# A change to a kernel

A Trainium2 kernel in raw Bass. Each change is traced through the code before it is run; then its result is given, and at the end why.

## The inputs

From the reference program:

~~~python
kernel_name = 'mk_conv_attn_hybrid_d4_conv_nchw512_r4_70652c'
~~~

The reference program's inputs, by name, type and shape:

~~~text
x: float32 [16, 128, 28, 28]
L0_conv_first_factor: float32 [32, 128]
L0_conv_core_tensor: float32 [32, 32, 3, 3]
L0_conv_last_factor: float32 [128, 32]
L0_conv_bias: float32 [128]
L1_conv_w_sieve1: float32 [128, 128]
L1_conv_w_sieve2: float32 [128, 128]
L1_conv_w_source: float32 [128, 128]
L1_conv_w_lin: float32 [128, 128]
L2_attn_Wq: float32 [128, 128]
L2_attn_Wk: float32 [128, 128]
L2_attn_Wv: float32 [128, 128]
L2_attn_Wo: float32 [128, 128]
L2_ffn_Ws: float32 [128, 8]
L2_ffn_bs: float32 [8]
L2_ffn_W1: float32 [8, 128, 512]
L2_ffn_b1: float32 [8, 512]
L2_ffn_W2: float32 [8, 512, 128]
L2_ffn_b2: float32 [8, 128]
L3_attn_w_qkv: float32 [128, 384]
L3_attn_b_qkv: float32 [384]
L3_attn_w_out: float32 [128, 128]
L3_attn_b_out: float32 [128]
L3_ffn_gate_weight: float32 [16, 128]
L3_ffn_w1: float32 [16, 512, 128]
L3_ffn_w2: float32 [16, 128, 512]
~~~

## The kernel

This version passes the check below. Parts that the changes do not touch are left out, as marked.

~~~python
import numpy as np
import concourse.bass as bass
from concourse import mybir
from contextlib import ExitStack
fp32 = mybir.dt.float32
bf16 = mybir.dt.bfloat16
i32 = mybir.dt.int32
ALU = mybir.AluOpType
ACT = mybir.ActivationFunctionType
AX = mybir.AxisListType
P = 128
B = 16
HW = 28
S = HW * HW
# ... lines 15 to 20 left out
        self.eng, self.sem, self.first, self.per_turn, self.n = eng, sem, first, per_turn, 0
    def link(self, ins):
        self.n += 1
        ins.then_inc(self.sem, 1)
        self.eng.wait_ge(self.sem, self.first + self.n)
    def done(self):
        assert self.n == self.per_turn, (self.n, self.per_turn)
class Mem:
# ... lines 29 to 31 left out
    def sb(self, name, shape, dt=fp32):
        return self.stack.enter_context(self.nc.sbuf_tensor(f"{self.stage}_{name}", shape, dt))
    def ps(self, name, shape, dt=fp32):
        return self.stack.enter_context(self.nc.psum_tensor(f"{self.stage}_{name}", shape, dt))
    def sem(self, name):
        self.sems.append(self.nc.alloc_semaphore(f"{self.stage}_{name}"))
        return self.sems[-1]
# ... lines 39 to 42 left out
def conv_stage(nc, a, R):
# ... lines 44 to 46 left out
    with ExitStack() as stack:
        m = Mem(nc, stack, "conv")
        ft3 = m.sb("ft3", [P, KW, RQ])
        core = m.sb("core", [RQ, KW, KW * RQ])
# ... lines 51 to 111 left out
        def run(eng, turn):
            turn(0, None, None)
            turn(1, 0, None)
            with eng.Fori(0, PAIRS - 1) as i:
                for j in range(2):
                    turn(2 * i + j + 2, 2 * i + j + 1, 2 * i + j)
            turn(None, B - 1, B - 2)
            turn(None, None, B - 1)
# ... lines 120 to 258 left out
MROWS = 3
# ... lines 260 to 264 left out
SEG = 256
# ... lines 266 to 268 left out
def checkerboard(t, dst_t):
    pairs = [(t[:, 0:SEG], dst_t[:, 0:SEG])]
# ... lines 271 to 277 left out
def attn_inputs(nc, a, R, qd, kd, vd, names, dilated):
    heads, dim = (D_HEADS, D_DIM) if dilated else (A_HEADS, A_DIM)
    chunks = D_CHUNKS if dilated else [(c * P, P) for c in range(S // P)]
    with ExitStack() as stack:
# ... lines 282 to 331 left out
        def run(eng, norm, project):
            norm(0, True)
            with eng.Fori(0, PAIRS - 1) as i:
                for j in two:
                    project(2 * i + j, i, j, lambda: norm(2 * i + j + 1, False))
            project(B - 2, PAIRS - 1, 0, lambda: norm(B - 1, False))
            project(B - 1, PAIRS - 1, 1, lambda: None)
# ... lines 339 to 531 left out
class Turn:
    def __init__(self, e, lo=None, half=None):
        self.e, self.lo, self.half = e, e if lo is None else lo, e // 2 if half is None else half
    @staticmethod
    def looped(i, c):
        return Turn(2 * i + c, c, i + c // 2)
    def plus(self, n):
        return Turn(self.e + n, self.lo + n, self.half + (self.lo + n) // 2 - self.lo // 2)
    @property
    def side(self):
        return self.lo % 2
    def wait(self, eng, sem, f):
        if f(self.lo) > 0:
            eng.wait_ge(sem, f(self.e))
class Pipeline:
    def __init__(self, steps, rotate, images, older=False):
        self.images = images
# ... lines 549 to 556 left out
        self.first = [0, count(self.of[-1])]
        self.first.append(self.first[1] + count(self.of[0]))
        self.first.append(self.first[2] + count(self.of.get(1, self.of["mid"])))
        self.per_turn = count(self.of["mid"])
    def base(self, lo, e):
# ... lines 562 to 565 left out
        return self.first[3] + self.per_turn * (e - 2) if lo < self.images else self.base(2, e - 1) + sum(
            x[0] in self.rotate for x in self.of[self.images - 1])
    def turn(self, t):
        out, n = [], 0
        for x in self.of.get(t.lo, self.of["mid"]):
            if x[0] in self.rotate:
                out.append((x, self.base(t.lo, t.e) + n, (self.base(t.lo, t.lo) + n) % 2, self.base(t.lo, t.lo) + n))
                n += 1
# ... lines 574 to 589 stand in the diff
TOK = 112
NCH = S // TOK
FF = 512
class Experts:
    def __init__(self, experts, picks):
# ... lines 595 to 598 left out
        self.rows = self.n * REGION + self.spare * TILE
GELU = Experts(8, 1)
SILU = Experts(16, 2)
NEWTON = 3
class Links(Chain):
    def link(self, ins):
        self.n += 1
        ins.then_inc(self.sem, 1)
    def ready(self):
        if self.n:
            self.eng.wait_ge(self.sem, self.first + self.n)
class Router:
    def __init__(self, nc, m, a, R, ex, weight, bias, xs, keep, ident=None):
        self.nc, self.a, self.R, self.ex, self.xs = nc, a, R, ex, xs
        self.weight, self.bias = weight, bias
        E, K = ex.n, ex.picks
        self.place, self.region = keep["place"], keep["region"]
        self.posa, self.gates, self.gates_t = keep.get("posa"), keep.get("gates"), keep.get("gates_t")
# ... lines 617 to 620 left out
        self.before = m.sb("r_before", [TOK, P], bf16)
        self.ones = m.sb("r_ones", [TOK, P], bf16)
        self.rev = m.sb("r_rev", [P, E])
        if K == 1:
# ... lines 625 to 633 stand in the diff
        self.lg = m.sb("r_lg", [TOK, NCH, E])
        self.eq = m.sb("r_eq", [TOK, NCH, E])
        self.sc = m.sb("r_sc", [TOK, NCH, E])
        self.oh = m.sb("r_oh", [TOK, K, NCH, E])
        self.ohb = m.sb("r_ohb", [TOK, NCH, E], bf16)
        self.slot = m.sb("r_slot", [TOK, NCH, E])
# ... lines 640 to 650 left out
        self.den = m.sb("r_den", [TOK, NCH])
        if K == 2:
            self.w1 = m.sb("r_w1", [TOK, NCH])
# ... lines 654 to 666 stand in the diff
        self.s_xt = m.sem("r_rows_ready")
        self.s_oh = m.sem("r_picks_ready")
# ... lines 669 to 688 left out
    def sp_setup(self, sp):
        E = self.ex.n
        loads = [(self.center[:], self.a["center"]), (self.w[:], self.a[self.weight]), (self.xc[:, 0, :], self.a["before"]),
                 (self.rev[:], self.a[f"rev{E}"]), (self.place[0][:], self.a[f"region{E}"])]
        if self.ex.picks == 1:
# ... lines 694 to 712 stand in the diff
    def dve_setup(self, dve):
        dve.wait_ge(self.s_w, self.WEIGHTS)
# ... lines 715 to 720 left out
    def dve_rows(self, dve, im, rot):
        nc, E = self.nc, self.ex.n
        im.wait(dve, self.s_xt, lambda e: e)
        im.wait(dve, self.s_cs, lambda e: self.PLACE_LINKS * e)
# ... lines 725 to 736 left out
    def dve_picks(self, dve, im):
        nc, E, K = self.nc, self.ex.n, self.ex.picks
        ch = Links(dve, self.s_ch, self.PICK_LINKS * im.e, self.PICK_LINKS)
        lg, oh = self.lg, self.oh
# ... lines 741 to 749 left out
        if K == 1:
# ... lines 751 to 754 left out
            ch.link(nc.vector.tensor_tensor(lg[:], self.eq[:], self.each(self.lbias), ALU.add))
        else:
            ch.ready()
# ... lines 758 to 764 stand in the diff
            ch.ready()
            ch.link(nc.vector.tensor_tensor(self.eq[:], src[:], self.over(self.top[:, k, :]), ALU.is_equal))
# ... lines 767 to 771 left out
            ch.link(nc.vector.tensor_reduce(self.best[:], self.sc[:], AX.X, ALU.max))
            yield
            ch.ready()
            ch.link(nc.vector.tensor_tensor(oh[:, k], self.sc[:], self.over(self.best[:]), ALU.is_equal))
# ... lines 776 to 782 stand in the diff
            nc.vector.tensor_copy(self.ohb[:], oh[:, 0]).then_inc(self.s_oh, 1)
            nc.vector.tensor_tensor(self.df[:], lg[:], self.over(self.top[:, 0, :]), ALU.subtract).then_inc(self.s_df, 1)
        else:
            nc.vector.tensor_tensor(self.ohb[:], oh[:, 0], oh[:, 1], ALU.add).then_inc(self.s_oh, 1)
# ... lines 787 to 790 left out
        ch = Links(dve, self.s_cs, self.PLACE_LINKS * im.e, self.PLACE_LINKS)
# ... lines 792 to 819 left out
        nc, E = self.nc, self.ex.n
# ... lines 821 to 832 left out
        nc, E = self.nc, self.ex.n
# ... lines 834 to 854 left out
    def dve_gates(self, dve, im, ch):
# ... lines 856 to 874 left out
        ch.link(nc.vector.tensor_tensor(self.eq[:], self.oh[:, 0], self.over(self.w1[:]), ALU.mult))
        yield
        ch.ready()
        ch.link(nc.vector.tensor_tensor(self.sc[:], self.oh[:, 1], self.over(self.w2[:]), ALU.mult))
# ... lines 879 to 881 left out
    def pe_gate(self, pe, im, rot):
        pe.wait_ge(self.s_gate, im.e + 1)
        for c in range(NCH):
# ... lines 885 to 900 stand in the diff
        self.nc.gpsimd.memset(self.hold[:], 0.0).then_inc(self.s_hold, 1)
    def pool_scatter(self, pool, im, n):
# ... lines 903 to 908 left out
        pool.indirect_dma_start(self.xs, bass.IndirectOffsetOnAxis(ap=self.posi[im.side][:, k, c:c + 1], axis=0),
# ... lines 910 to 913 left out
def route_tail(nc, a, ex, xs, table, keep, stage, early, s_early, positions=None, counts=None):
    E, K, NT = ex.n, ex.picks, ex.tiles
# ... lines 916 to 918 left out
    with ExitStack() as stack:
# ... lines 920 to 942 left out
        pt = m.ps("turned", [P, BANK])
# ... lines 944 to 951 left out
        with nc.Block() as block:
            @block.sync
            def _(sp):
# ... lines 955 to 962 left out
                for e in range(E):
                    row = sp.value_load(fill[0:1, e:e + 1], min_val=0, max_val=E * REGION - TILE)
                    sp.dma_start(xs[bass.ds(row, TILE), :], zrow[:]).then_inc(s_zero, 16)
# ... lines 966 to 1015 left out
def attention(nc, a, R, qd, kd, vd):
    HEADS4 = 4
    FULL = S // P
    LEFT = S - 32
    UI = 4 * (FULL * HEADS4 + 1)
    PH = UI // 4
    BPH = FULL + 1
    BUN = 4 * BPH
    NP = 20
# ... lines 1025 to 1066 left out
    pipe = Pipeline(steps, ("max", "turn", "compact", "den", "add"), B)
    def image_of(t, x):
        late = (x[0] == "weigh" and weigh_after(x[1]) >= UI) or x == ("take", 3) or x[0] in ("compact", "den", "add")
        return t.plus(-1) if late else t
    with ExitStack() as stack:
# ... lines 1072 to 1080 left out
        pick = m.sb("pick", [P, 16], bf16)
# ... lines 1082 to 1102 left out
        rot = [m.ps(f"rot{b}", [P, 2, BANK]) for b in two]
# ... lines 1104 to 1109 left out
        s_free = m.sem("rot_free")
# ... lines 1111 to 1125 left out
        with nc.Block() as block:
            @block.sync
            def _(sp):
                def load(img, g):
# ... lines 1130 to 1133 left out
                def load_v(img):
                    sp.dma_start(v[img.side][:, :, :].rearrange("k c n -> k (c n)"),
                                 vd[0][bass.ds(img.e, 1), :, :].rearrange("b k n -> (b k) n")).then_inc(s_vl[img.side], 16)
# ... lines 1137 to 1142 left out
                def do(t):
                    nxt = t.plus(1)
                    if t.lo < 0:
                        load_v(nxt)
                    for (x, pos, b, lo) in pipe.turn(t):
                        if x == ("load", 0) and t.lo < B - 1:
                            t.wait(sp, s_o, lambda e: 4 * e)
                            load_v(nxt)
                        if x[0] == "turn":
                            g = x[1]
                            img = nxt if g == 0 else t
                            sp.wait_ge(s_free, pos + 1)
                            for r in range(MROWS):
                                sp.dma_start(q[img.side][g][QROWS + r:QROWS + r + 1, :, :],
                                             mt[g][4 * r:4 * r + 4, :]).then_inc(s_mr[g], 16)
                        if x[0] == "load" and t.lo < B - 2:
# ... lines 1159 to 1165 stand in the diff
                nc.gpsimd.memset(zero[:], 0.0).then_inc(s_zero, 1)
                pool.wait_ge(s_zero, 1)
                pool.wait_ge(s_w, WEIGHTS)
                def do(t):
                    for (x, pos, b, lo) in pipe.turn(t):
                        im = image_of(t, x)
                        if x[0] == "max" and x[1] in (GM - 1, NMX - 1):
                            g = x[1] // GM
                            pool.wait_ge(s_free, pos + 1)
                            ch = Chain(pool, s_ch, 8 * (t.e + 1) + 4 * g, 4)
                            ch.link(nc.gpsimd.tensor_tensor(mx[:, g, FULL, :], mxl[:, g:g + 1].broadcast_to([P, HEADS4]), own[:], ALU.mult))
                            ch.link(nc.gpsimd.tensor_tensor(neg_rest[:, 0], zero[:], mx[:, g], ALU.subtract))
                            ch.link(nc.gpsimd.tensor_tensor(mp[g][:, :, 0, :], neg_rest[:, 0], zero[:], ALU.add))
                            ch.link(nc.gpsimd.tensor_tensor(neg_rest[:, 1], neg_rest[:, 0], mp[g][:, :, 0, :], ALU.subtract))
                            ch.done()
                            nc.gpsimd.tensor_tensor(mp[g][:, :, 1, :], neg_rest[:, 1], zero[:], ALU.add).then_inc(s_mp, 1)
                            pool.wait_ge(s_mp, 4 * (t.e + 1) + 2 * g + 1)
                            nc.gpsimd.tensor_tensor(mp[g][:, :, 2, :], neg_rest[:, 1], mp[g][:, :, 1, :], ALU.subtract).then_inc(s_mp, 1)
                        if x == ("take", 3):
                            pool.wait_ge(s_o, 4 * im.e + 4)
                            im.wait(pool, s_oc, lambda e: e)
                            for g in two:
                                nc.gpsimd.tensor_tensor(o_part[:, g, :], o[g][:], side_of[:, g:g + 1].broadcast_to([P, S]), ALU.mult).then_inc(s_op, 1)
                            pool.wait_ge(s_op, 2 * im.e + 2)
                            nc.gpsimd.tensor_tensor(o_both[:], o_part[:, 0, :], o_part[:, 1, :], ALU.add).then_inc(s_oc, 1)
                pipe.run(pool, do)
            @block.tensor
            def _(pe):
                def do(t):
                    nxt = t.plus(1)
                    for (x, pos, b, lo) in pipe.turn(t):
                        im = image_of(t, x)
                        if lo is not None and lo >= 2:
                            pe.wait_ge(s_free, pos - 1)
                        if x[0] == "score":
# ... lines 1201 to 1206 left out
                            t.wait(pe, s_ex, lambda e: UI * e + bank_left_by(t.side, n) + 1)
# ... lines 1208 to 1230 left out
                        if x[0] == "turn":
# ... lines 1232 to 1235 left out
                            rows = rot[b][0:MROWS * 4, 0, 0:FULL * P // 2].bitcast(bf16)
                            for c in range(FULL):
                                nc.tensor.transpose(rows[:, c * P:(c + 1) * P], mp[g][:, c, :, :].rearrange("k p h -> k (p h)"), ident[:])
                            nc.tensor.matmul(rot[b][0:MROWS * 4, 1, 0:16], mp[g][:, FULL, :, :].rearrange("k p h -> k (p h)"), pick[:], start=True, stop=True).then_inc(s_fill, 1)
                        if x[0] == "weigh":
# ... lines 1241 to 1245 left out
                            if c == 0:
                                t.wait(pe, s_o, lambda e: 4 * e + n // BPH)
# ... lines 1248 to 1259 left out
                        if x[0] == "den":
                            pe.wait_ge(s_free, pos_rec + 1)
# ... lines 1262 to 1265 left out
                        if x[0] == "add":
                            pe.wait_ge(s_free, pos_on + 1)
# ... lines 1268 to 1272 left out
            def _(act):
                def do(t):
                    for (x, pos, b, lo) in pipe.turn(t):
                        im = image_of(t, x)
                        if x[0] == "score":
                            n = x[1]
                            last = (n - NP) // PH * BPH + (n - NP) % PH // HEADS4
                            if (n - NP) % PH % HEADS4 == 0:
                                t.wait(act, s_av, lambda e: BUN * e + last + 1)
                            act.wait_ge(s_sc, UI * t.e + n + 1)
                            nc.scalar.activation(e_[:, n % NP, :], sbank[(n + t.side) % 3][:, 0:HS], ACT.Exp, scale=A_DIM ** -0.5).then_inc(s_ex, 1)
                        if x[0] == "take":
                            ph = x[1]
                            act.wait_ge(s_av, BUN * im.e + BPH * (ph + 1))
                            if ph == 0:
                                im.wait(act, s_oc, lambda e: e)
                            nc.scalar.activation(o[ph // 2][:, ph % 2 * HS:(ph % 2 + 1) * HS], acc[:, 0:HS], ACT.Copy).then_inc(s_o, 1)
# ... lines 1290 to 1298 left out
            def _(dve):
# ... lines 1300 to 1303 left out
                def do(t):
                    nxt, prv = t.plus(1), t.plus(-1)
                    for (x, pos, b, lo) in pipe.turn(t):
                        if x == ("turn", 0):
                            nxt.wait(dve, s_mr[0], lambda e: 16 * MROWS * e)
                        if x == ("turn", 1):
                            t.wait(dve, s_mr[1], lambda e: 16 * MROWS * e)
                        if lo is not None:
                            dve.wait_ge(s_fill, pos + 1)
                        if x[0] == "max":
                            g, i = divmod(x[1], GM)
                            into = mx[:, g, i // HEADS4, i % HEADS4:i % HEADS4 + 1] if i < GM - 1 else mxl[:, g:g + 1]
                            nc.vector.tensor_reduce(into, rot[b][:, :, 0:HS], AX.XY, ALU.max).then_inc(s_free, 1)
                        if x[0] == "turn":
                            nc.vector.tensor_copy(mt[x[1]][:, 0:FULL * P], rot[b][0:MROWS * 4, 0, 0:FULL * P // 2].bitcast(bf16))
                            nc.vector.tensor_copy(mt[x[1]][:, FULL * P:S], rot[b][0:MROWS * 4, 1, 0:16]).then_inc(s_free, 1)
                        if x[0] == "compact":
                            nc.vector.reciprocal(rec[:], rot[b][:, 0, 0:BLK]).then_inc(s_free, 1)
                        if x[0] == "den":
                            dve.wait_ge(s_oc, prv.e + 1)
                            nc.vector.tensor_tensor(halves(on[:]), rot[b][:, :, 0:HS], halves(o_both[:]), ALU.mult).then_inc(s_free, 1)
                        if x[0] == "add":
                            r = halves(R[:, prv.e, :])
                            nc.vector.tensor_tensor(r, rot[b][:, :, 0:HS], r, ALU.add).then_inc(s_free, 1)
                pipe.run(dve, do)
OWN = 2 * SEG + 16
def dilated_inputs(nc, a, R, qd, kd, vd):
    with ExitStack() as stack:
# ... lines 1332 to 1373 left out
        def run(eng, norm, project):
            norm(0, True)
            with eng.Fori(0, PAIRS - 1) as i:
                for j in two:
                    project(2 * i + j, i, j, lambda: norm(2 * i + j + 1, False))
            project(B - 2, PAIRS - 1, 0, lambda: norm(B - 1, False))
            project(B - 1, PAIRS - 1, 1, lambda: None)
        with nc.Block() as block:
            @block.sync
            def _(sp):
# ... lines 1384 to 1390 left out
                with sp.Fori(0, PAIRS) as i:
                    for j in two:
# ... lines 1393 to 1400 left out
                        sp.dma_start(vd[1][bass.ds(img, 1), :, :].rearrange("b k n -> (b k) n"), v16[j][:]).then_inc(s_stored[j], 16)
# ... lines 1402 to 1540 left out
def dilated_attention(nc, a, R, qd, kd, vd, xs, keep):
    NP = 16
# ... lines 1543 to 1552 left out
    def steps(finish, exps, maxima, older):
        out = []
        def score(n):
            if exps:
                out.append(("score", n))
            for gr in range(GROUPS):
                if (exps and 8 * gr + 10 == n) or (finish and 8 * gr + 10 - D_UN == n):
                    out.append(("weigh", gr))
                if (exps and 8 * gr + 13 == n) or (finish and 8 * gr + 13 - D_UN == n):
                    out.append(("take", gr))
        for h in range(D_HEADS):
            score(2 * h)
            if maxima:
                out.append(("max", h))
            score(2 * h + 1)
            if maxima and h == 9:
# ... lines 1569 to 1593 stand in the diff
    with ExitStack() as stack:
        m = Mem(nc, stack, "dil")
        two = range(2)
# ... lines 1597 to 1606 left out
        mask_max = m.sb("mask_max", [16, 256])
        mask_exp = m.sb("mask_exp", [16, 256])
        q = [[m.sb(f"q{s}{g}", [D_KR, 8, OWN], bf16) for g in two] for s in two]
        k_ = [[m.sb(f"k{s}{g}", [D_KR, 8, OWN], bf16) for g in two] for s in two]
        v = [m.sb(f"v{s}", [P, 4, D_HEADS * (D_DIM + 1)]) for s in two]
        v16 = [m.sb(f"v16_{s}", [P, V16]) for s in two]
# ... lines 1613 to 1618 stand in the diff
        neg16 = m.sb("neg16", [16, 2, D_HEADS])
        zero = m.sb("zero", [P, 4, 8])
        mp = [m.sb(f"mp{b}", [P, 4, MROWS, 8], bf16) for b in two]
# ... lines 1622 to 1633 left out
        rot = [m.ps(f"rot{b}", [P, 2, BANK]) for b in two]
# ... lines 1635 to 1643 left out
        s_free = m.sem("rot_free")
        s_sc = m.sem("scores_ready")
        s_ex = m.sem("exps_ready")
        s_e16 = m.sem("exps16_ready")
        s_mx16 = m.sem("mx16_ready")
# ... lines 1649 to 1657 left out
        router = Router(nc, m, a, R, SILU, "L3_router", None, xs, keep, ident32)
        WEIGHTS = 16 * 9
        with nc.Block() as block:
            @block.sync
            def _(sp):
                def load(img, g):
# ... lines 1664 to 1667 left out
                def load_v(img):
                    sp.dma_start(v[img.side][:, :, :].rearrange("k c n -> k (c n)"),
                                 vd[0][bass.ds(img.e, 1), :, :].rearrange("b k n -> (b k) n")).then_inc(s_vl[img.side], 16)
                    sp.dma_start(v16[img.side][0:16, :], vd[1][bass.ds(img.e, 1), :, :].rearrange("b k n -> (b k) n")).then_inc(s_vl[img.side], 16)
                sp.wait_ge(s_zp, 1)
                sp.wait_ge(s_z, 1)
                load(Turn(0), 0)
                load(Turn(0), 1)
                for dst, name in ((wo, "L3_wo"), (b_out, "L3_bo"), (den_c, "L3_den_c"), (den_b, "L3_den_b"), (side_of, "L3_side"), (ones16, "L3_ones16"),
                                  (ident32, "ident"), (mask_max, "mask_max"), (mask_exp, "mask_exp")):
                    sp.dma_start(dst[:], a[name]).then_inc(s_w, 16)
                load(Turn(1), 0)
                load(Turn(1), 1)
                router.sp_setup(sp)
                def do(t):
                    nxt = t.plus(1)
                    if t.lo < 0:
                        load_v(nxt)
                    for (x, pos, b, lo) in pipe.turn(t):
                        if x == ("load", 0) and t.lo < B - 1:
# ... lines 1688 to 1699 stand in the diff
                            g = x[1]
                            img = nxt if g == 0 else t
                            sp.wait_ge(s_free, pos + 1)
                            for r in range(MROWS):
                                sp.dma_start(q[img.side][g][QROWS + r:QROWS + r + 1, :, :], mt[g][8 * r:8 * r + 8, :]).then_inc(s_mr[g], 16)
                        if x[0] == "load" and t.lo < B - 2:
                            g = x[1]
# ... lines 1707 to 1713 stand in the diff
                for g in two:
                    nc.gpsimd.memset(k_[1][g][0:QROWS, :, :].bitcast(fp32), 0.0)
# ... lines 1716 to 1718 left out
                router.pool_setup(pool)
                pool.wait_ge(s_zp, 1)
                pool.wait_ge(s_w, WEIGHTS)
                def do(t):
                    n = 6 * (t.e + 1)
                    for (x, pos, b, lo) in pipe.turn(t):
                        im = image_of(t, x)
# ... lines 1726 to 1734 left out
                        if x[0] == "max" and x[1] in (7, 15):
                            g = x[1] // 8
                            pool.wait_ge(s_free, pos + 1)
# ... lines 1738 to 1742 left out
                        if x[0] == "scatter":
                            router.pool_scatter(pool, im, x[1])
                        if x[0] == "max16":
                            pool.wait_ge(s_mx16, t.e + 2)
                            split(0, mx16[:, :].rearrange("k (g h) -> k g h", g=2), lambda r: neg16[:, r, :].rearrange("k (g h) -> k g h", g=2), lambda p: mp16[0:16, :, p, :], zero[0:16, 0:2, :])
                        if x[0] == "take":
                            gr = x[1]
                            pool.wait_ge(s_o, 4 * im.e + gr + 1)
                            if gr == 0:
                                im.wait(pool, s_oc, lambda e: 3 * e)
                            if gr >= 2:
                                pool.wait_ge(s_oc, 3 * im.e + gr - 1)
                            nc.gpsimd.tensor_tensor(o_part[:, gr % 2, :], o[gr][:], side_of[:, gr:gr + 1].broadcast_to([P, BANK]), ALU.mult).then_inc(s_op, 1)
                            if gr >= 1:
# ... lines 1757 to 1763 stand in the diff
                def do(t):
                    nxt = t.plus(1)
                    for (x, pos, b, lo) in pipe.turn(t):
                        im = image_of(t, x)
                        if lo is not None and lo >= 2:
                            pe.wait_ge(s_free, pos - 1)
                        if x[0] == "score":
# ... lines 1771 to 1777 left out
                            t.wait(pe, s_ex, lambda e: D_UN * e + bank_left_by(k) + 1)
# ... lines 1779 to 1799 left out
                        if x[0] == "turn":
# ... lines 1801 to 1804 left out
                            rows = rot[b][0:MROWS * 8, 0, 0:SEG].bitcast(bf16)
# ... lines 1806 to 1808 left out
                        if x[0] == "weigh":
# ... lines 1810 to 1813 left out
                            im.wait(pe, s_o, lambda e: 4 * e + gr)
# ... lines 1815 to 1828 left out
                        if x[0] == "den":
                            pe.wait_ge(s_free, pos_rec + 1)
# ... lines 1831 to 1834 left out
                        if x[0] == "score16":
# ... lines 1836 to 1840 left out
                        if x[0] == "weigh16":
                            pe.wait_ge(s_e16, t.e + 1)
                            for part in two:
                                for gr in range(GROUPS):
                                    for j in range(4):
                                        h = 4 * gr + j
                                        lhs = v16[t.side][:, 32 * h:32 * h + 32] if part == 0 else ones16[:, gr, :]
                                        ins = nc.tensor.matmul(rot[b][32 * j:32 * j + 32, 0, 16 * part:16 * part + 16], lhs,
# ... lines 1849 to 1867 stand in the diff
                    pos16 = None
                    for (x, pos, b, lo) in pipe.turn(t):
                        im = image_of(t, x)
                        if x[0] == "score":
                            k = x[1]
                            if k % 8 == 0:
                                t.wait(act, s_av, lambda e: 4 * e + k // 8 - 1)
                            act.wait_ge(s_sc, D_UN * t.e + k + 1)
                            nc.scalar.activation(e_[:, k % NP, :], sbank[k % 3][:], ACT.Exp, scale=D_DIM ** -0.5).then_inc(s_ex, 1)
                        if x[0] == "soft":
                            router.act_soft(act, im)
                        if x[0] == "score16":
                            pos16 = pos
                        if x[0] == "exp16":
                            act.wait_ge(s_free, pos16 + 1)
                            t.wait(act, s_on16, lambda e: e)
                            nc.scalar.activation(e16[0:16, :], sm[:], ACT.Exp, scale=D_DIM ** -0.5).then_inc(s_e16, 1)
                        if x[0] == "take":
                            gr = x[1]
                            act.wait_ge(s_av, 4 * im.e + gr + 1)
                            if gr == 0:
                                im.wait(act, s_oc, lambda e: 3 * e)
                            nc.scalar.activation(o[gr][:], acc[:], ACT.Copy).then_inc(s_o, 1)
                act.wait_ge(s_z, 1)
                for s in two:
                    for g in two:
# ... lines 1894 to 1900 stand in the diff
                    nc.vector.memset(k_[0][g][0:QROWS, :, :].bitcast(fp32), 0.0)
                    nc.vector.memset(q[0][g][0:QROWS, :, :].bitcast(fp32), 0.0)
# ... lines 1903 to 1909 left out
                router.dve_setup(dve)
                def do(t):
                    nxt, prv = t.plus(1), t.plus(-1)
                    for (x, pos, b, lo) in pipe.turn(t):
                        if x[0] == "rows":
                            router.dve_router(dve, prv, rot[b])
                        if lo is not None:
                            if x[0] == "turn":
                                (nxt if x[1] == 0 else t).wait(dve, s_mr[x[1]], lambda e: 16 * MROWS * e)
                            dve.wait_ge(s_fill, pos + 1)
# ... lines 1920 to 1929 stand in the diff
                        if x[0] == "compact":
                            nc.vector.reciprocal(rec[:], rot[b][:, 0, 0:P]).then_inc(s_free, 1)
                        if x[0] == "den":
                            dve.wait_ge(s_oc, 3 * prv.e + 3)
                            nc.vector.tensor_tensor(on[:], rot[b][:, 0, :], o_sum[0][:], ALU.mult).then_inc(s_free, 1)
                        if x[0] == "score16":
                            nc.vector.tensor_tensor(sm[:], rot[b][0:16, 0, 0:256], mask_exp[:], ALU.add).then_inc(s_free, 1)
                        if x[0] == "weigh16":
# ... lines 1938 to 1941 left out
                            nc.vector.tensor_tensor(on16[:], rot[b][:, 0, 0:16], rec16[:], ALU.mult).then_inc(s_free, 1)
                            dve.wait_ge(s_free, pos + 1)
# ... lines 1944 to 1950 stand in the diff
                        if x[0] == "rows":
                            router.dve_rows(dve, prv, rot[b]).then_inc(s_free, 1)
                            pos_rows, picks = pos, router.dve_picks(dve, prv)
                        if x[0] == "pick":
                            if x[1] == router.ROOT:
                                dve.wait_ge(s_free, pos_rows + 1)
                            next(picks)
                        if x[0] == "ranks":
                            router.dve_ranks(dve, image_of(t, x), rot[b]).then_inc(s_free, 1)
                            pos_ranks, places = pos, router.dve_places(dve, image_of(t, x))
                        if x[0] == "place":
                            if x[1] == 0:
                                dve.wait_ge(s_free, pos_ranks + 1)
# ... lines 1964 to 1970 stand in the diff
        m = Mem(nc, stack, stage)
        two = range(2)
# ... lines 1973 to 1975 left out
        router = m.sb("router", [P, E])
        ident = m.sb("ident", [P, P])
        before32 = m.sb("before32", [TOK, P])
        before = m.sb("before", [TOK, P], bf16)
# ... lines 1980 to 1994 left out
        lg = [m.sb(f"lg{j}", [TOK, NCH, E]) for j in two]
# ... lines 1996 to 1999 left out
        oh = [m.sb(f"oh{j}", [TOK, K, NCH, E]) for j in two]
        ohb = [m.sb(f"ohb{j}", [TOK, NCH, E], bf16) for j in two]
        lg2 = m.sb("lg2", [TOK, NCH, E])
        df = [m.sb(f"df{j}", [TOK, NCH, E if K == 1 else 1]) for j in two]
        dfe = [m.sb(f"dfe{j}", [TOK, NCH, E if K == 1 else 1]) for j in two]
        den = m.sb("den", [TOK, NCH])
# ... lines 2006 to 2010 left out
        slot = m.sb("slot", [TOK, NCH, E])
        pick = m.sb("pick", [TOK, NCH, E])
# ... lines 2013 to 2036 left out
        pt = m.ps("turned", [P, 2, BANK])
# ... lines 2038 to 2069 left out
        def run(eng, norm, assign):
            norm(0, True)
            with eng.Fori(0, PAIRS - 1) as i:
                for j in two:
                    assign(2 * i + j, j, lambda: norm(2 * i + j + 1, False))
            assign(B - 2, 0, lambda: norm(B - 1, False))
            assign(B - 1, 1, lambda: None)
        with nc.Block() as block:
            @block.sync
            def _(sp):
# ... lines 2080 to 2098 left out
                for e in range(E):
                    row = sp.value_load(fill[0:1, e:e + 1], min_val=0, max_val=E * REGION - TILE)
                    sp.dma_start(xs[bass.ds(row, TILE), :], zrow[:]).then_inc(s_zero, 16)
# ... lines 2102 to 2206 left out
            def _(dve):
# ... lines 2208 to 2229 left out
                def assign(img, j, last):
# ... lines 2231 to 2248 left out
                    if K == 1:
                        nc.vector.tensor_copy(ohb[j][:], oh[j][:, 0]).then_inc(s_oh, 1)
                        nc.vector.tensor_tensor(df[j][:], lg[j][:], over(top[j][:, 0, :]), ALU.subtract).then_inc(s_df, 1)
                    else:
                        ch.link(nc.vector.scalar_tensor_tensor(lg2[:], oh[j][:, 0], -3e38, lg[j][:], ALU.mult, ALU.add))
                        first_max(lg2[:], top[j][:, 1, :], oh[j][:, 1])
                        nc.vector.tensor_tensor(ohb[j][:], oh[j][:, 0], oh[j][:, 1], ALU.add).then_inc(s_oh, 1)
# ... lines 2256 to 2333 left out
        self.lo = c if i is None else c + UNROLL
# ... lines 2335 to 2347 left out
def first_tiles(sp, ex, table, xs, x, s_x):
    for t in range(AHEAD):
        row = sp.value_load(table[0:1, 0, t:t + 1], min_val=0, max_val=ex.rows - TILE)
        sp.dma_start(x[t][:], xs[bass.ds(row, TILE), :]).then_inc(s_x[t], 16)
def move_tiles(sp, ex, t, table, xs, x, s_x, s_px):
# ... lines 2353 to 2358 left out
    sp.dma_start(x[q][:], xs[bass.ds(row, TILE), :]).then_inc(s_x[q], 16)
def experts_gelu(nc, a, xs, ys, table, w1, w2, s_early):
    ex = GELU
    E, NT = ex.n, ex.tiles
    NX = 4
    with ExitStack() as stack:
# ... lines 2365 to 2381 left out
        py = [m.ps(f"py{n}", [P, BANK]) for n in two]
# ... lines 2383 to 2397 left out
        with nc.Block() as block:
            @block.sync
            def _(sp):
# ... lines 2401 to 2407 left out
                def tile(t):
                    move_tiles(sp, ex, t, table, xs, x, s_x, s_px)
                    if t.lo >= 2:
                        sp.wait_ge(s_y, t.t - 1)
                        sp.dma_start(ys[bass.ds(t.t * TILE - 2 * TILE, TILE), :], y[t.lo % 2][:]).then_inc(s_st[t.lo % 2], 16)
# ... lines 2413 to 2517 left out
        s_t = m.sem("turned")
# ... lines 2519 to 2565 left out
    ex = SILU
    E, NT = ex.n, ex.tiles
# ... lines 2568 to 2574 left out
        only = m.sb("only", [P, E, E])
# ... lines 2576 to 2732 left out
def routed_gelu(nc, a, R):
    xs = nc.dram_tensor("gelu_rows", (GELU.rows, P), fp32, kind="Internal").ap()
# ... lines 2735 to 2745 left out
        route(nc, a, R, GELU, dict(w="L2_router", b="L2_router_b"), xs, table, "r1", early, s_early, positions=positions, gates=gates)
        experts_gelu(nc, a, xs, ys, table, w1, w2, s_early)
        combine(nc, a, R, ys, positions, gates)
def dilated_and_routed(nc, a, R, out):
    xs = nc.dram_tensor("silu_rows", (SILU.rows, P), fp32, kind="Internal").ap()
    gates_d = nc.dram_tensor("silu_gates", (SILU.n, B, S), fp32, kind="Internal").ap()
    with ExitStack() as stack:
# ... lines 2753 to 2758 left out
        gates_t = m.sb("gates_t", [SILU.n, B, S])
# ... lines 2760 to 2766 left out
def program(nc, a, out):
    with ExitStack() as stack:
        m = Mem(nc, stack, "main")
        R = m.sb("resid", [P, B, S])
# ... lines 2771 to 2774 left out
        attn_inputs(nc, a, R, qd, kd, (v1,), dict(w=["L2_wq", "L2_wk", "L2_wv"]), False)
# ... lines 2776 to 2778 left out
def layouts(v):
# ... lines 2780 to 2840 left out
    for ex in (GELU, SILU):
# ... lines 2842 to 2846 left out
        rows = ex.tiles // 2 if ex.tiles > P else ex.tiles
# ... lines 2848 to 2860 left out
~~~

## The check

Each version is built for the chip and then run in the instruction-level simulator with its race detector on. The run must end, and the outputs must be finite and agree with the reference within bounds. A version can fail by a data race, a semaphore race, a deadlock, NaN or inf, wrong values, a read of memory that it has not written, or a refusal by the build. The simulator fills memory that was never written with NaN and refuses most reads of bytes that still belong to an earlier tile.

## Change 1, to the kernel above

~~~diff
--- before.py
+++ after.py
@@ -574,16 +574,8 @@
             else:
                 out.append((x, None, None, None))
         return out
-    def run(self, eng, do, peel=1, lead=0):
-        last = self.images - 1
-        first = 1 + 2 * lead
-        for e in range(-1, first):
-            do(Turn(e))
-        pairs = (last - 1) // 2 - (peel - 1) - lead
-        with eng.Fori(0, pairs) as i:
-            for c in (first, first + 1):
-                do(Turn.looped(i, c))
-        for e in range(first + 2 * pairs, self.images + 1):
+    def run(self, eng, do):
+        for e in range(-1, self.images + 1):
             do(Turn(e))
 TILE = 128
 REGION = T + TILE
@@ -625,9 +617,7 @@
             self.lbias = m.sb("r_lbias", [P, E])
         else:
             self.ident = ident
-            self.lg2 = m.sb("r_lg2", [TOK, NCH, E])
         self.hold = m.sb("r_hold", [P, 1])
-        self.image = m.sb("r_image", [P, S])
         self.xc = m.sb("r_xc", [TOK, NCH, P])
         self.xt = [m.sb(f"r_xt{j}", [TOK, NCH, P]) for j in two]
         self.raw = m.sb("r_raw", [TOK, NCH, E])
@@ -654,13 +644,13 @@
             self.w2 = m.sb("r_w2", [TOK, NCH])
             self.s_gd = m.sem("r_gates_stored")
             self.gate = m.sb("r_gate", [TOK, NCH, E])
+            self.turned = m.sb("r_gates_t", [E, S])
         self.posf = m.sb("r_posf", [TOK, K, NCH])
         self.posi = [m.sb(f"r_posi{j}", [TOK, K, NCH], i32) for j in two]
         self.s_w = m.sem("r_weights")
         self.s_set = m.sem("r_constants_set")
         self.s_wp = m.sem("r_router_product")
         self.s_wc = m.sem("r_router_centred")
-        self.s_im = m.sem("r_image_fetched")
         self.s_xc = m.sem("r_rows_centred")
         self.s_sq = m.sem("r_squares_ready")
         self.s_rs = m.sem("r_rstd_ready")
@@ -694,19 +684,14 @@
             loads.append((self.lbias[:], self.a[self.bias].broadcast_to([P, E])))
         for dst, src in loads:
             sp.dma_start(dst, src).then_inc(self.s_w, 16)
-    def sp_fetch(self, sp, im, s_free, pos):
-        src = self.R[:, bass.ds(im.e, 1), :].rearrange("p b s -> p (b s)")
-        sp.wait_ge(s_free, pos + 1)
-        sp.dma_start(self.image[:], src).then_inc(self.s_im, 16)
     def pe_rows(self, pe, im, rot):
         nc, E = self.nc, self.ex.n
         if im.lo == 0:
             pe.wait_ge(self.s_w, self.WEIGHTS)
             nc.tensor.matmul(rot[:, 0, 0:E], self.center[:], self.w[:], start=True, stop=True).then_inc(self.s_wp, 1)
             pe.wait_ge(self.s_wc, 1)
-        pe.wait_ge(self.s_im, 16 * (im.e + 1))
         for c in range(NCH):
-            tok = self.image[:, c * TOK:(c + 1) * TOK]
+            tok = self.R[:, im.e, c * TOK:(c + 1) * TOK]
             nc.tensor.matmul(rot[0:TOK, c // 4, c % 4 * P:(c % 4 + 1) * P], tok, self.center[:], start=True, stop=True)
             ins = nc.tensor.matmul(rot[0:TOK, 1, 3 * P + c * E:3 * P + (c + 1) * E], tok, self.wc[:], start=True, stop=True)
         return ins
@@ -758,7 +743,7 @@
             ch.link(nc.vector.tensor_tensor(lg[:], self.raw[:], self.over(self.rstd[:]), ALU.mult))
         yield
         for k in range(K):
-            src = lg if k == 0 else self.lg2
+            src = lg if k == 0 else self.slot
             ch.ready()
             ch.link(nc.vector.tensor_reduce(self.top[:, k, :], src[:], AX.X, ALU.max))
             yield
@@ -776,7 +761,7 @@
             yield
             if k < K - 1:
                 ch.ready()
-                ch.link(nc.vector.scalar_tensor_tensor(self.lg2[:], oh[:, 0], -3e38, lg[:], ALU.mult, ALU.add))
+                ch.link(nc.vector.scalar_tensor_tensor(self.slot[:], oh[:, 0], -3e38, lg[:], ALU.mult, ALU.add))
                 yield
         ch.ready()
         if K == 1:
@@ -885,16 +870,14 @@
             ins = self.nc.tensor.transpose(rot[0:self.ex.n, c // 4, c % 4 * TOK:(c % 4 + 1) * TOK], self.gate[:, c, :], self.ident[0:TOK, 0:TOK])
         return ins
     def dve_gate(self, dve, im, rot):
+        im.wait(dve, self.s_gd, lambda e: 16 * e)
         for b, cs in ((0, 4), (1, 3)):
-            ins = self.nc.vector.tensor_copy(self.image[0:self.ex.n, 4 * TOK * b:4 * TOK * b + cs * TOK], rot[0:self.ex.n, b, 0:cs * TOK])
+            ins = self.nc.vector.tensor_copy(self.turned[:, 4 * TOK * b:4 * TOK * b + cs * TOK], rot[0:self.ex.n, b, 0:cs * TOK])
         return ins
-    def dve_stored(self, dve, im):
-        if im.lo > 0:
-            dve.wait_ge(self.s_gd, 16 * im.e)
     def sp_gate(self, sp, im, s_free, pos):
-        dst = self.gates_t[:, bass.ds(im.e, 1), :].rearrange("e b s -> e (b s)")
+        dst = self.gates_t[:, im.e, :]
         sp.wait_ge(s_free, pos + 1)
-        sp.dma_start(dst, self.image[0:self.ex.n, :]).then_inc(self.s_gd, 16)
+        sp.dma_start(dst, self.turned[:]).then_inc(self.s_gd, 16)
     def sp_done(self, sp):
         sp.wait_ge(self.s_gd, 16 * B)
     def pool_setup(self, pool):
@@ -1159,7 +1142,7 @@
                             g = x[1]
                             sp.wait_ge(s_ex, UI * t.e + UI // 2 * (g + 1))
                             load(t.plus(2), g)
-                pipe.run(sp, do, peel=2)
+                pipe.run(sp, do)
             @block.gpsimd
             def _(pool):
                 nc.gpsimd.memset(zeros[:], 0.0)
@@ -1569,25 +1552,23 @@
                 out.append(("turn", 0))
             if exps and h == 2:
                 out.append(("turn", 1))
-            if maxima and h == 3:
+            if maxima and h == 6:
                 out.append(("max16",))
             if older:
                 out += route_steps(h, 2)
             if finish:
-                out += {4: [("compact",)], 6: [("den",)], 9: [("add",)], 10: [("fetch",)], 12: [("rows",)]}.get(h, [])
-                out += [("pick", n) for n in range(26) if 12 + n // 7 == h]
+                out += {4: [("compact",)], 6: [("den",)], 9: [("add",)], 11: [("rows",)]}.get(h, [])
+                out += [("pick", n) for n in range(26) if 11 + n // 6 == h]
             if older and not exps and h == D_HEADS - 1:
                 for n in range(D_HEADS):
                     out += route_steps(n, 1)
             if exps:
-                out += {7: [("score16",)], 9: [("load", 0)], 11: [("weigh16",)], 15: [("load", 1)]}.get(h, [])
-                if h == 9:
-                    out.append(("exp16",))
+                out += {5: [("score16",)], 7: [("exp16",)], 8: [("load", 0)], 10: [("weigh16",)], 15: [("load", 1)]}.get(h, [])
         return out
     pipe = Pipeline(steps, ("max", "max16", "turn", "compact", "den", "score16", "weigh16", "add", "rows", "ranks", "gate"), B, True)
     ROUTE_STEPS = ("ranks", "soft", "place", "gate", "store", "scatter")
     def image_of(t, x):
-        late = (x[0] in ("weigh", "take") and x[1] == 3) or x[0] in ("compact", "den", "add", "fetch", "rows", "pick")
+        late = (x[0] in ("weigh", "take") and x[1] == 3) or x[0] in ("compact", "den", "add", "rows", "pick")
         return t.plus(-x[-1] if x[0] in ROUTE_STEPS else -1 if late else 0)
     def bank_left_by(n):
         return n - 3 if n >= 3 else next(x for x in (-1, -2, -3) if (D_UN + x) % 3 == n)
@@ -1613,6 +1594,7 @@
         e_ = m.sb("exps", [P, NP, BANK])
         e16 = m.sb("exps16", [P, 256])
         sm = m.sb("masked_scores", [16, 256])
+        sm_max = m.sb("masked_for_max", [16, 256])
         mx = m.sb("mx", [P, D_HEADS, 4])
         mx16 = m.sb("mx16", [16, D_HEADS])
         neg_rest = m.sb("neg_rest", [P, 2, 4, 8])
@@ -1688,12 +1670,8 @@
                             t.wait(sp, s_o, lambda e: 4 * e)
                             t.wait(sp, s_on16, lambda e: e)
                             load_v(nxt)
-                        if x[0] == "add":
-                            pos_add = pos
                         if x[0] == "gate":
                             pos_gate = pos
-                        if x[0] == "fetch":
-                            router.sp_fetch(sp, image_of(t, x), s_free, pos_add)
                         if x[0] == "store":
                             router.sp_gate(sp, image_of(t, x), s_free, pos_gate)
                         if x[0] == "turn":
@@ -1707,7 +1685,7 @@
                             sp.wait_ge(s_ex, D_UN * t.e + D_UN // 2 * (g + 1))
                             sp.wait_ge(s_e16, t.e + 1)
                             load(t.plus(2), g)
-                pipe.run(sp, do, peel=2, lead=1)
+                pipe.run(sp, do)
                 router.sp_done(sp)
             @block.gpsimd
             def _(pool):
@@ -1757,7 +1735,7 @@
                                 pool.wait_ge(s_op, 4 * im.e + gr + 1)
                                 first = o_part[:, 0, :] if gr == 1 else o_sum[gr % 2][:]
                                 nc.gpsimd.tensor_tensor(o_sum[1 - gr % 2][:], first, o_part[:, gr % 2, :], ALU.add).then_inc(s_oc, 1)
-                pipe.run(pool, do, lead=1)
+                pipe.run(pool, do)
                 router.pool_done(pool)
             @block.tensor
             def _(pe):
@@ -1849,19 +1827,21 @@
                                                                e16[:, 16 * h:16 * h + 16], start=(gr == 0), stop=(gr == GROUPS - 1))
                             ins.then_inc(s_fill, 1)
                         if x[0] == "rows":
+                            pe.wait_ge(s_free, pos_add + 1)
                             router.pe_rows(pe, im, rot[b]).then_inc(s_fill, 1)
                         if x[0] == "ranks":
                             router.pe_ranks(pe, im, rot[b]).then_inc(s_fill, 1)
                         if x[0] == "gate":
                             router.pe_gate(pe, im, rot[b]).then_inc(s_fill, 1)
                         if x[0] == "add":
+                            pos_add = pos
                             pe.wait_ge(s_free, pos_on + 1)
                             pe.wait_ge(s_on16, im.e + 1)
                             parts = ((0, 0, 0, on[:, 0:SEG]), (0, SEG, 1, on[:, SEG:2 * SEG]), (1, 0, 2, on[:, SEG:2 * SEG]), (1, SEG, 0, on16[:]))
                             for bank, at, w, src in parts:
                                 ins = nc.tensor.matmul(rot[b][:, bank, at:at + (16 if (bank, at) == (1, SEG) else SEG)], wo[:, w, :], src, start=True, stop=True)
                             ins.then_inc(s_fill, 1)
-                pipe.run(pe, do, lead=1)
+                pipe.run(pe, do)
             @block.scalar
             def _(act):
                 def do(t):
@@ -1894,7 +1874,7 @@
                         ins = nc.scalar.activation(k_[s][g][QROWS:D_KR, :, :], zeros[QROWS:D_KR, 0:1].rearrange("p (h s) -> p h s", h=1).broadcast_to([MROWS, 8, OWN]),
                                                    ACT.Identity, bias=one[QROWS:D_KR, :])
                 ins.then_inc(s_ones, 1)
-                pipe.run(act, do, lead=1)
+                pipe.run(act, do)
             @block.vector
             def _(dve):
                 for g in two:
@@ -1920,10 +1900,9 @@
                         if x[0] == "max":
                             nc.vector.tensor_reduce(mx[:, x[1], :], rot[b][:, :, :].rearrange("k s (q n) -> k (s q) n", n=SEG), AX.X, ALU.max).then_inc(s_free, 1)
                         if x[0] == "max16":
-                            t.wait(dve, s_e16, lambda e: e)
-                            nc.vector.tensor_tensor(sm[:], rot[b][0:16, 0, 0:256], mask_max[:], ALU.add).then_inc(s_free, 1)
+                            nc.vector.tensor_tensor(sm_max[:], rot[b][0:16, 0, 0:256], mask_max[:], ALU.add).then_inc(s_free, 1)
                             dve.wait_ge(s_free, pos + 1)
-                            nc.vector.tensor_reduce(mx16[:], sm[:, :].rearrange("k (h n) -> k h n", n=16), AX.X, ALU.max).then_inc(s_mx16, 1)
+                            nc.vector.tensor_reduce(mx16[:], sm_max[:, :].rearrange("k (h n) -> k h n", n=16), AX.X, ALU.max).then_inc(s_mx16, 1)
                         if x[0] == "turn":
                             nc.vector.tensor_copy(mt[x[1]][:, 0:2 * SEG], rot[b][0:MROWS * 8, 0, 0:SEG].bitcast(bf16))
                             nc.vector.tensor_copy(mt[x[1]][:, 2 * SEG:OWN], rot[b][0:MROWS * 8, 1, 0:8].bitcast(bf16)).then_inc(s_free, 1)
@@ -1944,7 +1923,6 @@
                             dve.sem_inc(s_on16, 1)
                         if x[0] == "add":
                             y = rot[b][:, :, :].rearrange("p c n -> p (c n)")
-                            router.dve_stored(dve, prv)
                             for dst, src in checkerboard(R[:, prv.e, :], y):
                                 ins = nc.vector.scalar_tensor_tensor(dst, src, b_out[:], dst, ALU.add, ALU.add)
                             ins.then_inc(s_free, 1)
@@ -1964,7 +1942,7 @@
                             next(places)
                         if x[0] == "gate":
                             router.dve_gate(dve, image_of(t, x), rot[b]).then_inc(s_free, 1)
-                pipe.run(dve, do, lead=1)
+                pipe.run(dve, do)
 def route(nc, a, R, ex, names, xs, table, stage, early, s_early, positions=None, gates=None, counts=None, gates_t=None):
     E, K = ex.n, ex.picks
     with ExitStack() as stack:
~~~

### Trace

1. The diff, in order.
   - `Pipeline.run` loses `Fori`, `peel` and `lead`; it becomes a Python loop over e = -1..16.
   - Router buffers `r_lg2` (448 B) and `r_image` (3136 B) and semaphore `s_im` go; `r_gates_t` ([E, S], 3136 B) is added.
   - `sp_fetch` goes; `pe_rows` reads `self.R[:, im.e, ...]` directly.
   - `dve_picks` keeps the second-round logits in `self.slot`.
   - `dve_gate` writes `turned` after a wait on `s_gd`; `dve_stored` goes; `sp_gate` stores `turned`.
   - Step order: max16 moves 3→6, rows 12→11, picks start at 11 with six per head, score16 7→5, exp16 9→7, load 0 9→8, weigh16 11→10; fetch goes.
   - `sm_max` ([16, 256], 1024 B) is added; max16 loses its wait on `s_e16`.
   - PE records `pos_add` and waits on it before rows.

2. Unrolled loop. `Turn(e)` sets lo = e and half = e // 2, so `base(t.lo, t.e)` and `base(t.lo, t.lo)` agree and `side` is e % 2. The trips are -1, 0, 1, a middle one such as 7, then 15 and 16. The old loop ended with `range(first + 2 * pairs, self.images + 1)`, also at 16. At e = 16, base is `base(2, 15)` plus the rotating steps of turn 15, still the last printed arm. Guards such as `t.lo < B - 2` now see the true image: load runs in turn 13 for image 15 and not in turn 14. Indices are plain integers, so `R[:, im.e, ...]` on PE needs no register.

3. Rows from R. Who writes R for image t-1 before PE reads it? DVE's add ends with `ins.then_inc(s_free, 1)`, and PE runs `pe.wait_ge(s_free, pos_add + 1)`. `pos_add` is set in the add branch; add is at h = 9 and rows at h = 11 under the same `finish`, so it is bound in the same call. In turn 16 no max or weigh16 intervenes, and this explicit wait still orders the read. `s_free` counts DVE's consumption in rotation order, and the PSUM page of the Trainium skill gives VectorE a strict FIFO queue, so the last checkerboard piece stands behind the first. Later adds write other image slices. The operand is [128, 112] fp32 in SBUF, legal as stationary, with 128 output columns. Closed.

4. `turned`. For image 0, `im.wait` emits nothing; for image 7 it waits `s_gd` ≥ 112, for image 15, 240. Store e waits on `s_free` at `pos_gate + 1`, so the sequence is gate 0, store 0 (16), gate 1, store 1 (32). Two stores are never in flight together, since gate e needs store e-1 complete; the count of 16 cannot be met by mixed increments. Columns 0–447 and 448–783 are both written before the DMA. Could DVE wait on a store that SP issues only after something of DVE's own future? Store e-1 is issued in SP's preceding turn, or, in turn 16, in the earlier lag-2 steps; the waits before it concern earlier work. No cycle appears. `dve_stored` protected `image`, which no longer exists.

5. `slot` as scratch. Do places of image t-2 still read `slot` when picks of t-1 write it? `dve_rows` first runs `im.wait(dve, self.s_cs, lambda e: self.PLACE_LINKS * e)`, so all place links of the preceding image have landed before rows and hence before picks. Places of the current image come in a later turn or, in turn 16, after the picks at h = 15. Picks: n = 0..5 at h = 11, up to n = 24, 25 at h = 15; all 26 fit. Inside picks the write is linked and `ch.ready()` precedes the reduce.

6. Could that same `s_cs` wait hang, now that rows are at h = 11? It would if any lag-2 place stood at h = 12. The body of `route_steps` is left out. `route_steps(h, 2)` precedes rows within a head, so places at or before 11 are safe; the printed lines do not show one at 12.

7. max16 and `sm`. For `sm`: score16 of turn t+1 overwrites what ACT's exp16 of turn t read. DVE's weigh16 of turn t waits on PE, and PE waits `s_e16` ≥ t.e + 1, so that read is over. The removed wait is thereby not needed, as max16 no longer writes `sm`. For `sm_max`: the tensor_tensor writes, `dve.wait_ge(s_free, pos + 1)` stands before the reduce.

8. `mx16` lost the ordering that `s_e16` gave. Does Pool still read the old `mx16` when DVE rewrites it in turn t? Now score16 is at h = 5 and max16 at h = 6. DVE's score16 waits for PE's product with the `mp16` that Pool split from the old maxima, so Pool's read is over, taking the intended PE wait on `mp16` (its lines are left out). Pool's split order also stands: max16 follows max 6 and precedes max 7, as before, so the `s_mp` counts of `split(0, ...)` keep their order.

9. Other moved steps. exp16 (h = 7) finds `pos16` from h = 5. load 0 at h = 8 waits `s_ex` for 16 units, issued by h = 7, and `s_e16` for exp16 at 7. weigh16 (10) rewrites `on16` after add (9) on DVE, and that add waited for PE's read of `on16`. weigh16 waits for e16, and exp16's `s_on16` wait guards `e16` from the preceding image.

10. Space. Growth in the dilated stage is 3136 + 1024 - 3136 - 448 = +576 B; the full total cannot be formed because many allocations are left out.

11. Weighing. The riskiest new access is PE's direct read of R, closed by `pe.wait_ge(s_free, pos_add + 1)`; the next is `slot`, closed by the `s_cs` wait in `dve_rows`. What remains is the unseen place schedule and 576 B. The moves fit each other: score16 ahead of max16 replaces the removed wait. The forecast is a pass.

Verdict before the run: it passes the check (chance of passing: 83 in 100).

### Result

The version passed the check. It also gave the right result on a Trainium2 chip.

## Why change 1 passed

A near version failed with a data race:

~~~text
RaceCondition: Single-core race (core 0)
READ(dil_masked_scores) without proper synchronization with prior op WRITE(dil_masked_scores) which is DVE instruction #2582, but this READ is only synchronized with DVE instructions through #2581.
Prior Instruction I-31919 : DVE TensorTensor wait:S[dil_rot_filled]>=28 out=[dt.float32@dil_masked_scores_set:[[256, 16], [1, 256]]] in=[dt.float32@dil_rot1_set:[[1024, 16], [1, 256]], dt.float32@dil_mask_max_set:[[256, 16], [1, 256]]] op=AluOpType.add  update:S[dil_rot_free]++1
[cut]
~~~

From that version to this one:

~~~diff
--- before.py
+++ after.py
@@ -618,5 +618,4 @@
         else:
             self.ident = ident
-            self.lg2 = m.sb("r_lg2", [TOK, NCH, E])
         self.hold = m.sb("r_hold", [P, 1])
         self.xc = m.sb("r_xc", [TOK, NCH, P])
@@ -745,5 +744,5 @@
         yield
         for k in range(K):
-            src = lg if k == 0 else self.lg2
+            src = lg if k == 0 else self.slot
             ch.ready()
             ch.link(nc.vector.tensor_reduce(self.top[:, k, :], src[:], AX.X, ALU.max))
@@ -763,5 +762,5 @@
             if k < K - 1:
                 ch.ready()
-                ch.link(nc.vector.scalar_tensor_tensor(self.lg2[:], oh[:, 0], -3e38, lg[:], ALU.mult, ALU.add))
+                ch.link(nc.vector.scalar_tensor_tensor(self.slot[:], oh[:, 0], -3e38, lg[:], ALU.mult, ALU.add))
                 yield
         ch.ready()
@@ -1596,4 +1595,5 @@
         e16 = m.sb("exps16", [P, 256])
         sm = m.sb("masked_scores", [16, 256])
+        sm_max = m.sb("masked_for_max", [16, 256])
         mx = m.sb("mx", [P, D_HEADS, 4])
         mx16 = m.sb("mx16", [16, D_HEADS])
@@ -1901,8 +1901,7 @@
                             nc.vector.tensor_reduce(mx[:, x[1], :], rot[b][:, :, :].rearrange("k s (q n) -> k (s q) n", n=SEG), AX.X, ALU.max).then_inc(s_free, 1)
                         if x[0] == "max16":
-                            t.wait(dve, s_e16, lambda e: e)
-                            nc.vector.tensor_tensor(sm[:], rot[b][0:16, 0, 0:256], mask_max[:], ALU.add).then_inc(s_free, 1)
+                            nc.vector.tensor_tensor(sm_max[:], rot[b][0:16, 0, 0:256], mask_max[:], ALU.add).then_inc(s_free, 1)
                             dve.wait_ge(s_free, pos + 1)
-                            nc.vector.tensor_reduce(mx16[:], sm[:, :].rearrange("k (h n) -> k h n", n=16), AX.X, ALU.max).then_inc(s_mx16, 1)
+                            nc.vector.tensor_reduce(mx16[:], sm_max[:, :].rearrange("k (h n) -> k h n", n=16), AX.X, ALU.max).then_inc(s_mx16, 1)
                         if x[0] == "turn":
                             nc.vector.tensor_copy(mt[x[1]][:, 0:2 * SEG], rot[b][0:MROWS * 8, 0, 0:SEG].bitcast(bf16))
~~~

The easiest break was `sm`. The change puts score16 at h = 5, max16 at 6 and exp16 at 7. Score16 on DVE fills `sm`, and ACT's exp16 reads it after `act.wait_ge(s_free, pos16 + 1)` and a wait on `s_on16` that covers only earlier images. A max16 writing `sm` would now fall between the two.

The near version did that. Its prior instruction adds `dil_mask_max` into `dil_masked_scores`, so it is max16. Counting fills from the printed steps, with turn 0 emitted once in turn -1: that turn gives 16 max, max16 and turn 0, which is 18. Turn 0 then gives max 0 to 6, turn 1, score16 and max16, reaching 28, the `>=28` of the message. The unnamed READ is likely ACT's exp16 of that turn, whose wait covers score16 but not the later max16. The old `t.wait(dve, s_e16, lambda e: e)` covers only earlier images and emits nothing at image 0.

Here max16 writes `sm_max[:]`, and `dve.wait_ge(s_free, pos + 1)` orders its own reduce. In the kernel before the change max16 stood at h = 3, before score16 at 7 and exp16 at 9, so the wait on `s_e16` sufficed. The deciding rule, that a read and a write of the same bytes on two engines need an order, comes from the code and the message. The simulator and the chip both passed.

The trace in hindsight. Step 7 decided it: "max16 no longer writes `sm`". It did not spell out that max16 now stands between score16 and exp16 of the same turn, the pair that the near version's message likely shows.

Step 8 holds two false statements. One is: "max16 follows max 6 and precedes max 7, as before". Before the change max16 stood at h = 3, after max 3 and before max 4. Of the max steps Pool acts only on max 7 and max 15, so the order of its splits is the same. Another is that `mx16` lost an ordering that `s_e16` gave: that wait emitted nothing at image 0, where max16 already rewrites the maxima of turn -1, and later it reached only exp16 of the preceding turn, which uses maxima one write older. Step 11's "score16 ahead of max16 replaces the removed wait" falls with it. The printed DVE copy of `rot[b][0:MROWS * 8, 1, 0:8]` in turn suggests that turn, not score16, takes up `mp16`; turn 1 at h = 2 precedes max16 in both orders.

Steps 4, 5, 6 and 8 rest partly on left-out lines: `route_steps`, the place and rank bodies, and PE's wait on `mp16`. The pass settles the doubt in step 6 about a hang, and the fit in SBUF left open in step 10.

To carry over. When steps of a schedule are reordered, check for each shared scratch buffer whether another writer now falls between its fill and its read on another engine, and whether that writer's wait covers the read of that same turn.
